# A change to a kernel

A Trainium2 kernel in raw Bass. Each change is traced through the code before it is run; then its result is given, and at the end why.

## The inputs

From the reference program:

~~~python
kernel_name = 'mk_vit_tower_postln_d1_tok_img1024_r4_a9d4b1'
~~~

The reference program's inputs, by name, type and shape:

~~~text
x: float32 [64, 3, 96, 96]
L0_tok_g1: float32 [768]
L0_tok_b1: float32 [768]
L0_tok_W_mlp: float32 [768, 256]
L0_tok_b_mlp: float32 [256]
L0_tok_g2: float32 [256]
L0_tok_b2: float32 [256]
L0_attn_w_qkv: float32 [256, 768]
L0_attn_w_o: float32 [256, 256]
L0_attn_log_xi: float32 [16]
L0_ffn_gate_w: float32 [64, 256]
L0_ffn_gate_bias: float32 [64]
L0_ffn_eg_w: float32 [64, 128, 256]
L0_ffn_eu_w: float32 [64, 128, 256]
L0_ffn_ed_w: float32 [64, 256, 128]
L0_ffn_sg_w: float32 [256, 256]
L0_ffn_su_w: float32 [256, 256]
L0_ffn_sd_w: float32 [256, 256]
~~~

## The kernel

This version passes the check below. Parts that the changes do not touch are left out, as marked.

~~~python
from contextlib import ExitStack
import concourse.bass as bass
from concourse import mybir
F32 = mybir.dt.float32
U32 = mybir.dt.uint32
I32 = mybir.dt.int32
ALU = mybir.AluOpType
ACT = mybir.ActivationFunctionType
AX = mybir.AxisListType
ENG = mybir.EngineType
P = 128
IMAGES, SEQ = 64, 36
TOK = IMAGES * SEQ
TILES = TOK // P
PATCH = 768
PC = PATCH // P
D = 256
DC = D // P
HEADS, DH = 16, 16
HALF = HEADS // 2
CI = 8
CHUNKS = IMAGES // CI
CT = CI * SEQ
PAIRS = CI // 2
QP = 64 + SEQ
TRI = 3
GROUPS = -(-HEADS // TRI)
SETUP = PAIRS
VW = DH + 1
EXPERTS, INTER = 64, 128
NGROUP, TOPG, TOPK = 8, 4, 6
SHARED = 256
TOK_EPS = -1e-05
LN_EPS = 1e-05
MASKED = -1e30
# ... lines 36 to 42 stand in the diff
E_TILES = -(-((TOK * TOPK + EXPERTS * (P - 1)) // P) // SUMS) * SUMS
W_SLOTS = 8
T_OFF, T_EXPERT, T_SLOT, T_LOAD, T_COLS = 0, 1, 2, 3, 4
CONST_AT = {}
_n = 0
for _name, _w in (("ident", P), ("k_heads", HALF), ("v_heads", HEADS), ("cos", SEQ), ("sin", SEQ),
                  ("causal", SEQ), ("dist", SEQ), ("decays", HEADS), ("experts", EXPERTS), ("groups", NGROUP),
                  ("before", P), ("ones", P), ("region", EXPERTS), ("tile", 2), ("pad_row", ROW)):
    CONST_AT[_name] = (_n, _w)
    _n += _w
CONST_W = _n
SHARED_W = 2 * HALF * CT + CI * D + CI * HEADS * VW + 4 * CT
HEAD_ORDER = [h for h in range(HEADS) if h >> 1 & 1] + [h for h in range(HEADS) if not h >> 1 & 1]
def wait(eng, sem, value):
    if isinstance(value, int) and value <= 0:
        return
    eng.wait_ge(sem, value)
# ... lines 60 to 68 left out
def walk(eng, tiles, steps, slots=2, peel=0, begin=None):
    lag = max(l for _, l in steps)
    head = max(peel, slots * -(-(slots + lag) // slots))
    loops = (tiles - head) // slots
    def at(s, base, first, last):
        for step, l in steps:
            slot = (s - l) % slots
            visit = base + (s - l - slot) // slots
            if first and visit < 0 or last and visit * slots + slot >= tiles:
                continue
            step(visit * slots + slot, visit, slot)
    for s in range(head):
        at(s, 0, True, False)
    with eng.Fori(head // slots, head // slots + loops) as visit:
        if begin:
            begin(visit)
        for s in range(slots):
            at(s, visit, False, False)
    for s in range(head + slots * loops, tiles + lag):
        at(s, 0, False, True)
def program(nc, patches, w_tok, rows, b1_col, g1_col, w_q, w_k, w_qs, w_ks, w_v, w_o, gate_w, log_xi,
# ... lines 90 to 96 left out
    with ExitStack() as ctx:
        def sb(name, shape, dt=F32):
            return ctx.enter_context(nc.sbuf_tensor(name, shape, dt))
        def sem(name):
            return ctx.enter_context(nc.semaphore(name))
        banks = [ctx.enter_context(nc.psum_tensor(f"bank{i}", [P, 512], F32)) for i in range(8)]
        cst = sb("cst", [P, CONST_W])
        k_of = {n: cst[:, a:a + w] for n, (a, w) in CONST_AT.items()}
        ident = k_of["ident"]
        wt = sb("wt", [P, PC, D])
        wtg = sb("wtg", [P, PC, D])
        g1s = sb("g1s", [P, PC])
        b1s = sb("b1s", [P, PC])
        brow = sb("brow", [P, 3 * D + EXPERTS])
        tok_bias = sb("tok_bias", [P, D])
        g2b, b2b = brow[:, D:2 * D], brow[:, 2 * D:3 * D]
        gate_b = brow[:, 3 * D:]
        wq, wk, wqs, wks = sb("wq", [P, DC, D]), sb("wk", [P, DC, D]), sb("wqs", [P, DC, P]), sb("wks", [P, DC, P])
        wv, wo = sb("wv", [P, DC, D]), sb("wo", [P, DC, D])
        gw = sb("gw", [P, DC, EXPERTS])
        wsh = sb("wsh", [P, DC, 2 * SHARED])
# ... lines 118 to 120 left out
        minus_half = sb("minus_half", [P, 1])
        hT = sb("hT", [P, DC, TOK])
        big = ctx.enter_context(ExitStack())
        names = ("steps_settled pool_settled pe_settled sp_settled consts_in weights_in tok_w_in small_in late_in "
                 "half_set wtg_ready bias_mm tok_bias_ready xi_exp xi_rec bias_set "
                 "x_stats x_var x_rstd x_normed x_turned xT_out tok_mm "
                 "h_sum h_stats h_var h_rstd h_normed h_scaled h_ready h_turned hT_out v_mm v_out "
                 "qk_mm k_mul q_mul k_rot q_rot kexp_out q_out v_masked p_zero "
                 "scores_mm biased maxed shifted exped p_turned pT_act pT_dve pv_mm sum_inv attended "
                 "a_turned aT_out wo_mm r_sum r_stats r_var r_rstd h2_ready h2_turned h2T_out "
                 "gate_mm gate_sig score route_steps "
                 "top_inv h2_copied chosen ranked place "
                 "rows_ready counted counts_start zeros_set ids_made kept_h2 "
                 "tab slots_set table_set table_out table_in ends_out pads_out pads_out_pool sums_zeroed "
                 "sh_up_mm sh_silu sh_act sh_down_mm sh_added "
                 "x_turned_e xT_out_e meta up_mm silu act_ready act_turned actT_out down_mm y_ready "
                 "f_pairs f_first f_pool f_sum f_stats f_var f_rstd f_ready").split()
        S = {n: sem(n) for n in names}
        x_in, h_stored, v_stored = ([sem(f"{n}{u}") for u in range(A_SLOTS)] for n in ("x_in", "h_stored", "v_stored"))
        vrep_in, a_stored = [sem(f"vrep_in{r}") for r in range(PAIRS)], [sem(f"a_stored{u}") for u in range(2)]
        a_in, h_in = ([sem(f"{n}{u}") for u in range(2)] for n in ("a_in", "h_in"))
# ... lines 142 to 156 stand in the diff
        def carve(start, shape, letters):
            size = 1
            for n in shape:
                size *= n
            flat = shared[:, start:start + size]
# ... lines 162 to 171 stand in the diff
        vbd, _n = carve(_n, [PAIRS, 2, HEADS, VW], "r i h w")
        tmp, _n = carve(_n, [4, CT], "n t")
        assert _n <= SHARED_W
        sc = sb("sc", [P, 2, HEADS, SEQ])
        mx = sb("mx", [P, 2, HEADS])
        pr = sb("pr", [P, 2, HEADS * SEQ])
        pT = sb("pT", [P, 2, GROUPS, P])
        si = sb("si", [P, 2, HEADS])
        ao = sb("ao", [P, 2, D])
        ai = sb("ai", [P, 2, D])
        hi = sb("hi", [P, 2, D])
        aT = sb("aT", [P, 2, DC, P])
        h2Ts = sb("h2Ts", [P, 2, DC, P])
        h2 = sb("h2", [P, 2, D])
        dsp = sb("dsp", [P, 2, TOPK, ROW])
# ... lines 187 to 200 left out
        ids = sb("ids", [P, TILES], U32)
        zeros = sb("zeros", [P, D])
        acc = sb("acc", [P, TILES, D])
        kexp = [kexp0, acc[:, :, :].rearrange("p t d -> p (t d)")[:, 0:2 * HALF * CT].rearrange("p (a h t) -> p a h t", a=2, h=HALF)]
        sha, _n = carve(W_SLOTS * 3 * D, [SHARED // P, 2, 3 * P], "m a n")
# ... lines 206 to 212 left out
        moe, _n = carve(0, [W_SLOTS, 3 * D], "w n")
        xe = sb("xe", [P, SUMS, ROW])
        xeT = sb("xeT", [P, 2, DC, P])
        meta = sb("meta", [P, SUMS, 2])
        ids2 = sb("ids2", [P, SUMS], U32)
        sg = sb("sg", [P, 2, INTER])
        ae = sb("ae", [P, 2, INTER])
        aeT = sb("aeT", [P, 2, P])
        ye = sb("ye", [P, SUMS, D])
        si4, _n = carve(0, [E_SLOTS, SUMS, D], "u k d")
        assert _n <= SHARED_W
        of, _n = carve(_n, [E_SLOTS, D], "u d")
        block = ctx.enter_context(nc.Block())
        def rows_of(dram, t):
            return dram[bass.ds(t * P, P), :] if not isinstance(t, int) else dram[t * P:(t + 1) * P, :]
        def part_of(dram, t, rows):
            return dram[bass.ds(t * rows, rows), :] if not isinstance(t, int) else dram[t * rows:(t + 1) * rows, :]
        def cols_of(ap, t):
# ... lines 231 to 238 stand in the diff
            with eng.Fori(first // 4, past // 4) as e:
                _, some_ends = nc.values_load_multi_w_load_instructions(
                    ends[0:1, bass.ds(4 * e, 4)], engines=(engine,), min_val=0, max_val=SPARE - P,
                    skip_runtime_bounds_check_because="an expert has at most TOK rows in its region of TOK + P")
                for end in some_ends:
                    eng.dma_start(sent[bass.ds(end, P), :], k_of["pad_row"]).then_inc(S[signal], 16)
        def table_row(n):
            return table[0:1, n * T_COLS:(n + 1) * T_COLS] if isinstance(n, int) else table[0:1, bass.ds(n * T_COLS, T_COLS)]
        BLOCKS = TILES // 3
        @block.sync
        def _(sp):
            sp.dma_start(cst[:, :], consts).then_inc(S["consts_in"], 16)
            sp.dma_start(g1s[:, :], g1_col).then_inc(S["tok_w_in"], 16)
            sp.dma_start(b1s[:, :], b1_col).then_inc(S["tok_w_in"], 16)
            sp.dma_start(wt[:, :, :], w_tok).then_inc(S["tok_w_in"], 16)
            sp.dma_start(brow[:, :], rows.to_broadcast([P, 3 * D + EXPERTS])).then_inc(S["small_in"], 16)
            sp.dma_start(xi[:, :], log_xi.to_broadcast([P, HEADS])).then_inc(S["small_in"], 16)
            def load_x(t, n, u):
                wait(sp, S["x_turned"], t - A_SLOTS + 1)
                sp.dma_start(xs[:, u, :], rows_of(patches, t)).then_inc(x_in[u], 16)
# ... lines 259 to 274 stand in the diff
                for c in range(TRI):
                    sp.dma_start(vrep[c * SEQ:(c + 1) * SEQ, u % PAIRS, :, :],
                                 part_of(v_dram, t, 2 * SEQ).rearrange("(i k) d -> k i d", k=SEQ)).then_inc(vrep_in[u % PAIRS], 16)
            def zero_sums(t, n, u):
                rows = SUMS * (TOK + P) // (IMAGES // 2)
                sp.dma_start(part_of(sums, t, rows).rearrange("(t p) d -> p t d", t=4),
                             zeros[0:rows // 4, :].rearrange("p (a d) -> p a d", a=1).to_broadcast([rows // 4, 4, D])).then_inc(S["sums_zeroed"], 16)
            def store_a(t, n, u):
                sp.wait_ge(S["attended"], t + 1)
                for i in range(2):
                    sp.dma_start(part_of(a_dram, 2 * t + i, SEQ), ao[64 * i:64 * i + SEQ, u % 2, :]).then_inc(a_stored[u % 2], 16)
            walk_pairs(sp, [(load_v, 0), (zero_sums, 0), (store_a, SETUP + 2)])
            for u in range(2):
                sp.wait_ge(a_stored[u], 16 * 2 * CHUNKS * PAIRS // 2)
            def load_c(t, n, u):
# ... lines 290 to 293 left out
            walk(sp, TILES, [(load_c, 0)])
            sp.wait_ge(S["ends_out"], 1)
            for u in range(2):
                sp.wait_ge(rows_sent[u], 16 * TOPK * (TILES // 2))
# ... lines 298 to 315 left out
            walk(sp, E_TILES, [(load_e, 0)], SUMS, peel=W_SLOTS)
            for k in range(SUMS):
                sp.wait_ge(y_added[k], 16 * (E_TILES // SUMS))
            def load_sums(t, n, u):
                wait(sp, S["f_sum"], t - E_SLOTS + 1)
                each = sums.rearrange("(k n) d -> n k d", k=SUMS)
                rows = each[bass.ds(t * P, P), :, :] if not isinstance(t, int) else each[t * P:(t + 1) * P, :, :]
                sp.dma_start(si4[:, u, :, :], rows).then_inc(sums_in[u], 16)
            walk(sp, TILES, [(load_sums, 0)], E_SLOTS)
            for u in range(E_SLOTS):
                sp.wait_ge(o_stored[u], 16 * in_slot(u))
        @block.gpsimd
        def _(pool):
            pool.memset(minus_half[:, :], -0.5).then_inc(S["half_set"], 1)
            pool.memset(pr[:, :, :], 0.0).then_inc(S["p_zero"], 1)
            pool.memset(zeros[:, :], 0.0).then_inc(S["zeros_set"], 1)
# ... lines 332 to 341 stand in the diff
                pool.wait_ge(S["h_normed"], t + 1)
# ... lines 343 to 352 stand in the diff
            pool.tensor_copy(vbd[0:TRI * SEQ, :, :, :, DH].rearrange("p r i h -> p (r i) h"),
                             v_mask.rearrange("p (a h) -> p a h", a=1).to_broadcast([TRI * SEQ, CI, HEADS]))
            def mask_v(t, n, u):
                r = u % PAIRS
                pool.wait_ge(vrep_in[r], 16 * TRI * (2 * n + u // PAIRS + 1))
                wait(pool, S["pv_mm"], t - PAIRS + 1)
                for i in range(2):
                    last = pool.tensor_tensor(
                        vbd[0:TRI * SEQ, r, i, :, 0:DH], vrep[0:TRI * SEQ, r, i, :].rearrange("p (h d) -> p h d", h=HEADS),
                        v_mask.rearrange("p (h a) -> p h a", a=1).to_broadcast([TRI * SEQ, HEADS, DH]), ALU.mult)
                last.then_inc(S["v_masked"], 1)
            def shift(t, n, u):
                pool.wait_ge(S["maxed"], t + 1)
                pool.tensor_tensor(sc[0:QP, u % 2, :, :], sc[0:QP, u % 2, :, :],
                                   mx[0:QP, u % 2, :].rearrange("p (h a) -> p h a", a=1).to_broadcast([QP, HEADS, SEQ]),
                                   ALU.subtract).then_inc(S["shifted"], 1)
# ... lines 369 to 376 left out
            walk(pool, TILES, [(power("r_var", "r_rstd", ve, rs), 1), (send, 5)])
            pool.wait_ge(S["ends_out"], 1)
            for u in range(2):
                pool.wait_ge(rows_sent[u], 16 * TOPK * (TILES // 2))
# ... lines 381 to 390 left out
            def add_y(n, v, u):
                pool.wait_ge(S["y_ready"], n + 1)
                wait(pool, y_added[u], 16 * v)
                settled(pool, S["pool_settled"])
                pool.indirect_dma_start(sums, bass.IndirectOffsetOnAxis(ap=ids2[:, u:u + 1], axis=0),
                                        ye[:, u, :], None, compute_op=ALU.add).then_inc(y_added[u], 16)
            pool.wait_ge(S["sums_zeroed"], 16 * (IMAGES // 2))
            walk(pool, E_TILES, [(meta_out, 1), (add_y, 4)], SUMS)
            def f_pool(t, n, u):
                pool.wait_ge(sums_in[u], 16 * (n + 1))
                pool.tensor_tensor(si4[:, u, 2, :], si4[:, u, 2, :], si4[:, u, 3, :], ALU.add).then_inc(S["f_pool"], 1)
            walk(pool, TILES, [(f_pool, 0), (power("f_var", "f_rstd", ve, rs), 1)], E_SLOTS)
        @block.scalar
        def _(act):
            act.wait_ge(S["small_in"], 32)
# ... lines 406 to 428 stand in the diff
                c, k_out = 2 * n + u // PAIRS, kexp[u // PAIRS]
                if u % PAIRS == 1:
                    act.wait_ge(S["k_rot"], c + 1)
                    wait(act, S["scores_mm"], (c - 1) * PAIRS)
                    for h in range(HALF):
                        last = act.activation(k_out[:, 0, h, :], krot[:, :], ACT.Copy, scale=k_of["k_heads"][:, h:h + 1])
                    last.then_inc(S["kexp_out"], 1)
                if u % PAIRS == 3:
                    act.wait_ge(S["qk_mm"], 3 * c + 3)
                    for h in range(HALF):
                        act.activation(k_out[:, 1, h, :], banks[7][:, 0:CT], ACT.Copy, scale=k_of["k_heads"][:, h:h + 1])
                    act.activation(qT[:, u // PAIRS, 1, :], banks[6][:, 0:CT], ACT.Copy).then_inc(S["q_out"], 1)
            def exps(t, n, u):
                act.wait_ge(S["shifted"], t + 1)
                wait(act, S["p_turned"], t - 1)
                act.activation(pr[0:QP, u % 2, :], sc[0:QP, u % 2, :, :], ACT.Exp).then_inc(S["exped"], 1)
            def pT_out(t, n, u):
                act.wait_ge(S["p_turned"], t + 1)
                wait(act, S["pv_mm"], t - 1)
                act.activation(pT[0:TRI * SEQ, u % 2, 0:4, 0:QP], banks[2][0:TRI * SEQ, 0:4 * QP].rearrange("p (g q) -> p g q", g=4),
                               ACT.Copy).then_inc(S["pT_act"], 1)
            walk_pairs(act, [(spread_k, 0), (pT_out, SETUP + 1), (exps, SETUP)])
            def aT_out(t, n, u):
                act.wait_ge(S["a_turned"], t + 1)
                wait(act, S["wo_mm"], t - 1)
                act.activation(aT[:, u, :, :], banks[0][:, 0:D], ACT.Copy).then_inc(S["aT_out"], 1)
            def h2T_out(t, n, u):
                act.wait_ge(S["h2_turned"], t + 1)
                wait(act, S["gate_mm"], t - 1)
                turned = banks[2][:, 0:D].rearrange("p (c k) -> p c k", c=DC)
                act.activation(h2Ts[:, u, :, :], turned, ACT.Copy)
                act.activation(cols_of(hT, t), turned, ACT.Copy).then_inc(S["h2T_out"], 1)
# ... lines 461 to 464 left out
            def keep_h2(t, n, u):
                act.wait_ge(S["h2_ready"], t + 1)
                act.activation(at(acc, t), h2[:, u, :], ACT.Copy).then_inc(S["kept_h2"], 1)
            def copy_h2(t, n, u):
                act.wait_ge(S["kept_h2"], t + 1)
                wait(act, rows_sent[u], 16 * TOPK * n)
                row = acc[:, bass.ds(t, 1), :] if not isinstance(t, int) else acc[:, t:t + 1, :]
                act.activation(dsp[:, u, :, 0:D], row.to_broadcast([P, TOPK, D]), ACT.Copy).then_inc(S["h2_copied"], 1)
            walk(act, TILES, [(h2T_out, 2), (aT_out, 0), (keep_h2, 2), (gate_out, 2), (copy_h2, 4)])
# ... lines 474 to 479 left out
            def xeT_out(n, v, u):
                act.wait_ge(S["x_turned_e"], n + 1)
                wait(act, S["up_mm"], n - 1)
                act.activation(xeT[:, u % 2, :, :], banks[u % 2][:, 0:D], ACT.Copy).then_inc(S["xT_out_e"], 1)
# ... lines 484 to 487 left out
            def aeT_out(n, v, u):
                act.wait_ge(S["act_turned"], n + 1)
                wait(act, S["down_mm"], n - 1)
                act.activation(aeT[:, u % 2, :], banks[4 + u % 2][:, 0:P], ACT.Copy).then_inc(S["actT_out"], 1)
            walk(act, E_TILES, [(silu, 2), (aeT_out, 3), (xeT_out, 0)], SUMS)
# ... lines 493 to 495 left out
            walk(act, TILES, [(store_o, 0)], E_SLOTS)
        @block.vector
        def _(dve):
            dve.wait_ge(S["tok_w_in"], 48)
            for c in range(PC):
                last = dve.tensor_scalar(wtg[:, c, :], wt[:, c, :], g1s[:, c:c + 1], None, ALU.mult)
            last.then_inc(S["wtg_ready"], 1)
            dve.wait_ge(S["small_in"], 32)
            dve.wait_ge(S["bias_mm"], 1)
            dve.tensor_tensor(tok_bias[:, :], banks[7][:, 0:D], brow[:, 0:D], ALU.add).then_inc(S["tok_bias_ready"], 1)
            dve.wait_ge(S["tok_bias_ready"], 1)
            dve.wait_ge(S["xi_exp"], 1)
            dve.wait_ge(S["consts_in"], 16)
            dve.reciprocal(xi[:, :], xi[:, :]).then_inc(S["xi_rec"], 1)
            dve.wait_ge(S["xi_rec"], 1)
            dve.tensor_tensor(xi[:, :], xi[:, :], k_of["decays"], ALU.mult).then_inc(S["xi_rec"], 1)
            dve.wait_ge(S["xi_rec"], 2)
            for h in range(HEADS):
# ... lines 514 to 553 stand in the diff
                return ap.rearrange("p (i k) -> p i k", i=CI)
            def rotate(t, n, u):
                c = 2 * n + u // PAIRS
                if u % PAIRS > 1:
                    return
                table = ("cos", "sin")
                mul, done, out = (("k_mul", "k_rot", krot[:, :]), ("q_mul", "q_rot", qT[:, u // PAIRS, 0, :]))[u % PAIRS]
                part = tmp[:, 2 * (u % PAIRS):2 * (u % PAIRS) + 2, :]
                dve.wait_ge(S["qk_mm"], 3 * c + 1 + u % PAIRS)
                wait(dve, S[done], c)
                for k in range(2):
                    dve.tensor_tensor(images(part[:, k, :]), images(banks[6 + k][:, 0:CT]), per_image(k_of[table[k]]), ALU.mult).then_inc(S[mul], 1)
                dve.wait_ge(S[mul], 2 * c + 2)
                if u % PAIRS == 0:
                    wait(dve, S["kexp_out"], c)
                else:
                    wait(dve, S["scores_mm"], (c - 1) * PAIRS)
                dve.tensor_tensor(out, part[:, 0, :], part[:, 1, :], ALU.add).then_inc(S[done], 1)
            def soft(t, n, u):
                dve.wait_ge(S["scores_mm"], t + 1)
                wait(dve, S["exped"], t - 1)
                for half in range(2):
                    last = dve.scalar_tensor_tensor(
# ... lines 577 to 579 left out
                        op0=ALU.mult, op1=ALU.add)
# ... lines 581 to 588 left out
            def divide(t, n, u):
# ... lines 590 to 594 left out
                dve.tensor_tensor(ao[0:QP, u % 2, :].rearrange("p (h d) -> p h d", h=HEADS), o[:, :, 0:DH],
                                  si[0:QP, u % 2, :].rearrange("p (h a) -> p h a", a=1).to_broadcast([QP, HEADS, DH]),
                                  ALU.mult).then_inc(S["attended"], 1)
            walk_pairs(dve, [(soft, SETUP), (rotate, 0), (pT_out, SETUP + 1), (divide, SETUP + 2)])
            def r_sum(t, n, u):
                dve.wait_ge(S["wo_mm"], t + 1)
                dve.wait_ge(h_in[u], 16 * (n + 1))
                dve.tensor_tensor(hl[:, u, :], banks[1][:, 0:D], hi[:, u, :], ALU.add).then_inc(S["r_sum"], 1)
            r_bn, r_aggr, r_eps = norm_steps(lambda u: [hl[:, u, :]], st2, mv2, ve, LN_EPS, "r_stats", "r_var")
# ... lines 604 to 606 left out
            def r_norm(t, n, u):
# ... lines 608 to 610 left out
                dve.tensor_scalar(h2[:, u, :], hl[:, u, :], mv2[:, u, 0:1], rs[:, u, :], ALU.subtract, ALU.mult).then_inc(S["h2_ready"], 1)
# ... lines 612 to 618 left out
            def add_bias(t, n, u):
                dve.wait_ge(S["gate_sig"], t + 1)
                dve.tensor_tensor(rt[:, u, 1, :], rt[:, u, 0, :], gate_b, ALU.add).then_inc(S["score"], 1)
# ... lines 622 to 636 left out
            def group_mask(t, n, u):
                after(4, t)
                dve.tensor_reduce(gm[:, u, 0, :], geq[:, u, :, :].rearrange("p j g -> p g j"), AX.X, ALU.add).then_inc(S["route_steps"], 1)
            def mask_scores(t, n, u):
                after(5, t)
                dve.tensor_tensor(by_group(rt[:, u, 2, :]), by_group(rt[:, u, 1, :]), beside(gm[:, u, 0, :], 2, [NGROUP, EXPERTS // NGROUP]),
                                  ALU.mult).then_inc(S["route_steps"], 1)
# ... lines 644 to 651 left out
            def top_sum(t, n, u):
                after(7, t)
                dve.tensor_reduce(tsum[:, u, 0:1], t8[:, u, 0:TOPK], AX.X, ALU.add).then_inc(S["route_steps"], 1)
# ... lines 655 to 658 left out
            def top_eps(t, n, u):
                after(9, t)
                dve.tensor_scalar(tsum[:, u, 1:2], tsum[:, u, 0:1], 1e-8, None, ALU.add).then_inc(S["top_inv"], 1)
            def choose(t, n, u):
                after(10, t)
                wait(dve, S["ranked"], t - 1)
                dve.tensor_reduce(chosen[:, u, :], teq[:, u, :, :].rearrange("p j g -> p g j"), AX.X, ALU.add).then_inc(S["chosen"], 1)
# ... lines 666 to 668 left out
            def count(t, n, u):
                dve.wait_ge(S["ranked"], t + 1)
                dve.tensor_tensor(place[:, u, :], banks[4 + u][:, 0:EXPERTS], counts[:, u, :], ALU.add).then_inc(S["place"], 1)
                dve.tensor_tensor(counts[:, 1 - u, :], banks[4 + u][:, EXPERTS:2 * EXPERTS], counts[:, u, :], ALU.add).then_inc(S["counted"], 1)
            def place_all(t, n, u):
                dve.wait_ge(S["place"], 4 * t + 1)
                dve.wait_ge(S["counted"], t + 1)
                dve.tensor_tensor(place[:, u, :], place[:, u, :], k_of["region"], ALU.add).then_inc(S["place"], 1)
            def place_chosen(t, n, u):
                dve.wait_ge(S["place"], 4 * t + 2)
                dve.tensor_tensor(tpl[:, u, :, :], teq[:, u, :, :], beside(place[:, u, :], 1, [TOPK, EXPERTS]), ALU.mult).then_inc(S["place"], 1)
            def place_sum(t, n, u):
                dve.wait_ge(S["place"], 4 * t + 3)
                dve.tensor_reduce(dest[:, u, :], tpl[:, u, :, :], AX.X, ALU.add).then_inc(S["place"], 1)
            def finish_rows(t, n, u):
# ... lines 684 to 686 left out
                i = ids[:, t:t + 1] if isinstance(t, int) else ids[:, bass.ds(t, 1)]
                dve.tensor_copy(dsp[:, u, :, D + 1].bitcast(U32), i.to_broadcast([P, TOPK]))
                dve.tensor_scalar(dsp[:, u, :, D], t8[:, u, 0:TOPK], tsum[:, u, 0:1], None, ALU.mult)
# ... lines 690 to 692 left out
            walk(dve, TILES, [(r_sum, 1), (add_bias, 3), (r_start, 1), (group_max, 3), (r_aggr, 1), (group_top, 3), (r_eps, 1),
# ... lines 694 to 696 left out
            def shared_out(b):
                for m in range(SHARED // P):
# ... lines 699 to 701 left out
                    dve.tensor_tensor(sha[:, m, 1, :], sha[:, m, 0, :], banks[2 * m + 1][:, 0:3 * P], ALU.mult).then_inc(S["sh_act"], 1)
                dve.wait_ge(S["sh_down_mm"], b + 1)
                for c in range(3):
                    tile = 3 * b + c
                    last = dve.tensor_tensor(acc[:, tile, :], banks[4 + 2 * (b % 2) + c // 2][:, (c % 2) * D:(c % 2 + 1) * D], acc[:, tile, :], ALU.add)
# ... lines 707 to 714 left out
            then(dve.tensor_tensor(begin, cnt, k_of["region"], ALU.add))
            then(dve.tensor_copy(ends[:, :], begin[0:1, :]))
            dve.sem_inc(S["ends_out"], 1)
            dve.wait_ge(S["kept_h2"], TILES)
            then(dve.tensor_scalar(tiles, cnt, float(P - 1), None, ALU.add))
# ... lines 720 to 723 left out
            then(dve.tensor_tensor_scan(until, tiles, tiles, 0.0, ALU.add, ALU.bypass))
            then(dve.tensor_tensor(start, until, tiles, ALU.subtract))
            for b in range(2):
# ... lines 727 to 730 left out
                then(dve.tensor_reduce(v[0], part[0], AX.X, ALU.add))
                then(dve.tensor_tensor(part[1], part[0], tiles, ALU.mult))
                then(dve.tensor_reduce(v[1], part[1], AX.X, ALU.add))
                then(dve.scalar_tensor_tensor(out=part[2], in0=start, scalar=n, in1=some, op0=ALU.is_le, op1=ALU.mult))
                then(dve.tensor_reduce(v[2], part[2], AX.X, ALU.add))
                then(dve.scalar_tensor_tensor(out=part[3], in0=start, scalar=n, in1=some, op0=ALU.is_equal, op1=ALU.mult))
                then(dve.tensor_reduce(v[3], part[3], AX.X, ALU.add))
                then(dve.tensor_tensor(v[4], n, v[1], ALU.subtract))
                then(dve.tensor_scalar(v[4], v[4], float(P), None, ALU.mult))
                then(dve.tensor_scalar(v[5], v[0], float(CAP), None, ALU.mult))
                then(dve.tensor_tensor(v[4], v[4], v[5], ALU.add))
# ... lines 742 to 753 left out
            def act_out(n, v, u):
                dve.wait_ge(S["silu"], n + 1)
                wait(dve, S["act_turned"], n - 1)
                dve.tensor_tensor(ae[:, u % 2, :], sg[:, u % 2, :], banks[2 + u % 2][:, INTER:2 * INTER], ALU.mult).then_inc(S["act_ready"], 1)
            def y_out(n, v, u):
# ... lines 759 to 761 left out
                dve.tensor_scalar(ids2[:, u:u + 1], meta[:, u, 1:2].bitcast(U32), u * (TOK + P), None, ALU.add)
                dve.tensor_scalar(ye[:, u, :], banks[6 + u % 2][:, 0:D], meta[:, u, 0:1], None, ALU.mult).then_inc(S["y_ready"], 1)
            walk(dve, E_TILES, [(act_out, 2), (y_out, 4)], SUMS)
            dve.wait_ge(S["sh_added"], BLOCKS)
            def f_pairs(t, n, u):
                dve.wait_ge(sums_in[u], 16 * (n + 1))
                dve.tensor_tensor(si4[:, u, 0, :], si4[:, u, 0, :], si4[:, u, 1, :], ALU.add).then_inc(S["f_pairs"], 1)
            def f_first(t, n, u):
                dve.wait_ge(S["f_pairs"], t + 1)
                dve.tensor_tensor(hl[:, u % 2, :], at(acc, t), si4[:, u, 0, :], ALU.add).then_inc(S["f_first"], 1)
            def f_sum(t, n, u):
                dve.wait_ge(S["f_first"], t + 1)
                dve.wait_ge(S["f_pool"], t + 1)
                dve.tensor_tensor(hl[:, u % 2, :], hl[:, u % 2, :], si4[:, u, 2, :], ALU.add).then_inc(S["f_sum"], 1)
            f_bn, f_aggr, f_eps = norm_steps(lambda u: [hl[:, u % 2, :]], st2, mv2, ve, LN_EPS, "f_stats", "f_var")
            def f_start(t, n, u):
                dve.wait_ge(S["f_sum"], t + 1)
                f_bn(t, n, u)
            def f_norm(t, n, u):
# ... lines 781 to 787 stand in the diff
            for c in range(PC):
                last = pe.matmul(banks[7][:, 0:D], b1s[:, c:c + 1].to_broadcast([P, P]), wt[:, c, :], start=(c == 0), stop=(c == PC - 1))
            last.then_inc(S["bias_mm"], 1)
            pe.wait_ge(S["wtg_ready"], 1)
            pe.wait_ge(S["consts_in"], 16)
            def turn_x(t, n, u):
                pe.wait_ge(S["x_normed"], t + 1)
                wait(pe, S["xT_out"], t)
                for c in range(PC):
                    last = pe.transpose(banks[c // 3][:, (c % 3) * P:(c % 3 + 1) * P], xs[:, u, c * P:(c + 1) * P], ident)
# ... lines 798 to 823 stand in the diff
            pe.wait_ge(S["xT_out"], TILES)
            def project_qk(t, n, u):
                c, r = 2 * n + u // PAIRS, u % PAIRS
                if r == 3:
                    return
                if r == 0:
                    wait(pe, S["q_out"], c)
                else:
                    pe.wait_ge(S[("k_mul", "q_mul")[r - 1]], 2 * c + 2)
                for b, w, half in (((6, wk, 0), (7, wks, 0)), ((6, wq, 0), (7, wqs, 0)), ((6, wq, 1), (7, wk, 1)))[r]:
                    for d in range(DC):
                        tokens = hT[:, d, c * CT:(c + 1) * CT] if isinstance(c, int) else hT[:, d, bass.ds(c * CT, CT)]
                        last = pe.matmul(banks[b][:, 0:CT], w[:, d, half * P:(half + 1) * P], tokens, start=(d == 0), stop=(d == DC - 1))
                last.then_inc(S["qk_mm"], 1)
            def scores(t, n, u):
# ... lines 839 to 850 left out
            def turn(t, n, u):
# ... lines 852 to 854 left out
                for g in range(GROUPS):
                    w = min(TRI, HEADS - TRI * g) * SEQ
                    b, k = (2, g) if g < 4 else (3, g - 4)
                    last = pe.transpose(banks[b][0:w, k * QP:(k + 1) * QP], pr[0:QP, u % 2, g * TRI * SEQ:g * TRI * SEQ + w], ident[0:QP, 0:QP])
# ... lines 859 to 878 left out
            def turn_a(t, n, u):
                pe.wait_ge(a_in[u], 16 * (n + 1))
                wait(pe, S["aT_out"], t)
                for c in range(DC):
                    last = pe.transpose(banks[0][:, c * P:(c + 1) * P], ai[:, u, c * P:(c + 1) * P], ident)
                last.then_inc(S["a_turned"], 1)
            def project(t, n, u):
                pe.wait_ge(S["aT_out"], t + 1)
                wait(pe, S["r_sum"], t)
                for c in range(DC):
                    last = pe.matmul(banks[1][:, 0:D], aT[:, u, c, :], wo[:, c, :], start=(c == 0), stop=(c == DC - 1))
                last.then_inc(S["wo_mm"], 1)
            def turn_h2(t, n, u):
                pe.wait_ge(S["h2_ready"], t + 1)
                wait(pe, S["h2T_out"], t)
                for c in range(DC):
                    last = pe.transpose(banks[2][:, c * P:(c + 1) * P], h2[:, u, c * P:(c + 1) * P], ident)
                last.then_inc(S["h2_turned"], 1)
            def gate(t, n, u):
                pe.wait_ge(S["h2T_out"], t + 1)
                wait(pe, S["gate_sig"], t)
                for c in range(DC):
                    last = pe.matmul(banks[3][:, 0:EXPERTS], h2Ts[:, u, c, :], gw[:, c, :], start=(c == 0), stop=(c == DC - 1))
# ... lines 902 to 907 left out
            walk(pe, TILES, [(rank, 4), (turn_h2, 2), (turn_a, 0), (gate, 2), (project, 0)])
            pe.wait_ge(S["h2T_out"], TILES)
            pe.wait_ge(S["gate_sig"], TILES)
            pe.wait_ge(S["counted"], TILES)
# ... lines 912 to 919 left out
            for b in range(BLOCKS):
                for m in range(SHARED // P):
                    wait(pe, S["sh_act"], 2 * b + m - 1)
                    for up in range(2):
                        for c in range(DC):
                            w = (up * (SHARED // P) + m) * P
                            last = pe.matmul(banks[2 * m + up][:, 0:3 * P], wsh[:, c, w:w + P], hT[:, c, b * 3 * P:(b + 1) * 3 * P],
                                             start=(c == 0), stop=(c == DC - 1))
# ... lines 928 to 934 left out
            def turn_xe(n, v, u):
                pe.wait_ge(rows_in[u], 16 * (v + 1))
                wait(pe, S["xT_out_e"], n - 1)
                for c in range(DC):
                    last = pe.transpose(banks[u % 2][:, c * P:(c + 1) * P], xe[:, u, c * P:(c + 1) * P], ident)
                last.then_inc(S["x_turned_e"], 1)
            of_tiles = {}
            def load_slots(v):
                settled(pe, S["pe_settled"])
                _, slots = nc.values_load_multi_w_load_instructions(
                    slot_row[0:1, bass.ds((v - 1) * SUMS, 2 * SUMS)], engines=(ENG.PE,), min_val=0, max_val=W_SLOTS - 1,
                    skip_runtime_bounds_check_because=CLAMPED)
                of_tiles.update({k - SUMS: slot for k, slot in enumerate(slots)})
            def weights(n, place, cols):
                if isinstance(n, int):
# ... lines 950 to 954 left out
            def up(n, v, u):
# ... lines 956 to 959 left out
                for c in range(DC):
                    last = pe.matmul(banks[2 + u % 2][:, 0:2 * INTER], xeT[:, u % 2, c, :], w[:, c * 2 * INTER:(c + 1) * 2 * INTER],
                                     start=(c == 0), stop=(c == DC - 1))
                last.then_inc(S["up_mm"], 1)
            def turn_act(n, v, u):
                pe.wait_ge(S["act_ready"], n + 1)
                wait(pe, S["actT_out"], n - 1)
                pe.transpose(banks[4 + u % 2][:, 0:P], ae[:, u % 2, :], ident).then_inc(S["act_turned"], 1)
# ... lines 968 to 971 left out
            walk(pe, E_TILES, [(up, 2), (turn_act, 3), (turn_xe, 0), (down, 4)], SUMS, begin=load_slots)
def shape_constants():
# ... lines 974 to 979 left out
    put("ident", p == np.arange(P)[None])
# ... lines 981 to 1004 left out
def kernel(**inputs):
# ... lines 1006 to 1009 left out
    def chunks(w):
        return np.ascontiguousarray(w.reshape(w.shape[0] // P, P, -1).transpose(1, 0, 2))
    x = g["x"]
    b, ch, hh, ww = x.shape
    patches = x.reshape(b, ch, hh // 16, 16, ww // 16, 16).transpose(0, 2, 4, 3, 5, 1).reshape(TOK, PATCH)
# ... lines 1015 to 1020 left out
    up = np.concatenate([eg, eu], axis=2).reshape(EXPERTS, DC, P, 2 * INTER).transpose(0, 2, 1, 3).reshape(EXPERTS, P, 2 * D)
    w_moe = np.concatenate([up, ed], axis=2)
    arrays = {
        "patches": patches, "w_tok": chunks(g["L0_tok_W_mlp"]),
        "rows": np.concatenate([g["L0_tok_b_mlp"], g["L0_tok_g2"], g["L0_tok_b2"], g["L0_ffn_gate_bias"]])[None],
        "b1_col": g["L0_tok_b1"].reshape(PC, P).T, "g1_col": g["L0_tok_g1"].reshape(PC, P).T,
# ... lines 1027 to 1033 left out
    for name, a in arrays.items():
        arrays[name] = np.ascontiguousarray(a)
        aps[name] = nc.dram_tensor(name, a.shape, mybir.dt.from_np(a.dtype), kind="ExternalInput").ap()
# ... lines 1037 to 1040 left out
~~~

## The check

Each version is built for the chip and then run in the instruction-level simulator with its race detector on. The run must end, and the outputs must be finite and agree with the reference within bounds. A version can fail by a data race, a semaphore race, a deadlock, NaN or inf, wrong values, a read of memory that it has not written, or a refusal by the build. The simulator fills memory that was never written with NaN and refuses most reads of bytes that still belong to an earlier tile.

## Change 1, to the kernel above

~~~diff
--- before.py
+++ after.py
@@ -36,7 +36,7 @@
 ROW = D + 2
 CAP = TOK + P
 SPARE = EXPERTS * CAP
-A_SLOTS = 4
+A_SLOTS = 3
 SUMS = 4
 POOL_PADS = 20
 E_SLOTS = 4
@@ -142,15 +142,15 @@
         o_stored, sums_in = ([sem(f"{n}{u}") for u in range(E_SLOTS)] for n in ("o_stored", "sums_in"))
         rows_sent = [sem(f"rows_sent{u}") for u in range(2)]
         w_in, rows_in, y_added = ([sem(f"{n}{u}") for u in range(SUMS)] for n in ("w_in", "rows_in", "y_added"))
-        hl = sb("hl", [P, 2, D])
-        st2 = sb("st2", [P, 2, 6])
-        mv2 = sb("mv2", [P, 2, 2])
-        ve = sb("ve", [P, 2, 1])
-        rs = sb("rs", [P, 2, 1])
-        st = sb("st", [P, 2, 2, 6])
-        mv = sb("mv", [P, 2, 2])
-        ve2 = sb("ve2", [P, 2, 1])
-        rs2 = sb("rs2", [P, 2, 1])
+        hl = sb("hl", [P, A_SLOTS, D])
+        st2 = sb("st2", [P, A_SLOTS, 6])
+        mv2 = sb("mv2", [P, A_SLOTS, 2])
+        ve = sb("ve", [P, A_SLOTS, 1])
+        rs = sb("rs", [P, A_SLOTS, 1])
+        st = sb("st", [P, A_SLOTS, 2, 6])
+        mv = sb("mv", [P, A_SLOTS, 2])
+        ve2 = sb("ve2", [P, A_SLOTS, 1])
+        rs2 = sb("rs2", [P, A_SLOTS, 1])
         qT = sb("qT", [P, 2, 2, CT])
         krot = sb("krot", [P, CT])
         shared = sb("shared", [P, SHARED_W])
@@ -162,10 +162,10 @@
             names = letters.split()
             return flat.rearrange(f"p ({letters}) -> p {letters}", **dict(zip(names[1:], shape[1:]))), start + size
         xs, _n = carve(0, [A_SLOTS, PATCH], "u n")
-        xT, _n = carve(_n, [2, PC, P], "u c n")
+        xT, _n = carve(_n, [A_SLOTS, PC, P], "u c n")
         hs, _n = carve(_n, [A_SLOTS, D], "u n")
         vs, _n = carve(_n, [A_SLOTS, D], "u n")
-        hTs, _n = carve(_n, [2, DC, P], "u c n")
+        hTs, _n = carve(_n, [A_SLOTS, DC, P], "u c n")
         assert _n <= SHARED_W
         kexp0, _n = carve(0, [2, HALF, CT], "a h t")
         vrep, _n = carve(_n, [PAIRS, 2, D], "r i d")
@@ -231,8 +231,10 @@
             return ap[:, :, bass.ds(t * P, P)] if not isinstance(t, int) else ap[:, :, t * P:(t + 1) * P]
         def at(ap, t):
             return ap[:, bass.ds(t, 1), :].rearrange("p a b -> p (a b)") if not isinstance(t, int) else ap[:, t, :]
+        def third(bank, u):
+            return banks[bank + u // 2][:, (u % 2) * D:(u % 2 + 1) * D]
         def in_slot(u):
-            return (TILES - u + 3) // 4
+            return (TILES - u + E_SLOTS - 1) // E_SLOTS
         def walk_pairs(eng, steps):
             walk(eng, IMAGES // 2, steps, 2 * PAIRS)
         def pads_out(eng, engine, first, past, signal):
@@ -259,16 +261,16 @@
                 if isinstance(t, int) and t == 1:
                     for dst, src in ((wv, w_v), (wq, w_q), (wk, w_k), (wqs, w_qs), (wks, w_ks)):
                         sp.dma_start(dst[:, :, :], src).then_inc(S["weights_in"], 16)
-                if isinstance(t, int) and t == A_SLOTS:
+                if isinstance(t, int) and t == 2 * A_SLOTS:
                     for dst, src in ((wo, w_o), (gw, gate_w), (wsh, w_shared), (dsh, d_shared)):
                         sp.dma_start(dst[:, :, :], src).then_inc(S["late_in"], 16)
             def store_h(t, n, u):
                 sp.wait_ge(S["h_ready"], t + 1)
                 sp.dma_start(rows_of(h_dram, t), hs[:, u, :]).then_inc(h_stored[u], 16)
-            walk(sp, TILES, [(load_x, 0), (store_h, 3)], A_SLOTS)
+            walk(sp, TILES, [(load_x, 0), (store_h, 4)], A_SLOTS)
             for u in range(A_SLOTS):
-                sp.wait_ge(v_stored[u], 16 * in_slot(u))
-                sp.wait_ge(h_stored[u], 16 * in_slot(u))
+                sp.wait_ge(v_stored[u], 16 * (TILES // A_SLOTS))
+                sp.wait_ge(h_stored[u], 16 * (TILES // A_SLOTS))
             sp.wait_ge(S["zeros_set"], 1)
             def load_v(t, n, u):
                 wait(sp, S["v_masked"], t - PAIRS + 1)
@@ -332,10 +334,10 @@
             pool.memset(counts[:, 0, :], 0.0).then_inc(S["counts_start"], 1)
             pool.iota(ids[:, :], [[P, TILES]], base=0, channel_multiplier=1).then_inc(S["ids_made"], 1)
             pool.wait_ge(S["half_set"], 1)
-            def power(name_in, name_out, src, dst):
+            def power(name_in, name_out, src, dst, slots=2):
                 def step(t, n, u):
                     pool.wait_ge(S[name_in], t + 1)
-                    pool.tensor_tensor(dst[:, u % 2, :], src[:, u % 2, :], minus_half[:, :], ALU.pow).then_inc(S[name_out], 1)
+                    pool.tensor_tensor(dst[:, u % slots, :], src[:, u % slots, :], minus_half[:, :], ALU.pow).then_inc(S[name_out], 1)
                 return step
             pool.wait_ge(S["small_in"], 32)
             def h_affine(t, n, u):
@@ -343,10 +345,10 @@
                 wait(pool, h_stored[u], 16 * n)
                 wait(pool, S["h_turned"], t - A_SLOTS + 1)
                 settled(pool, S["pool_settled"])
-                pool.tensor_tensor(hs[:, u, :], hl[:, u % 2, :], g2b, ALU.mult).then_inc(S["h_scaled"], 1)
+                pool.tensor_tensor(hs[:, u, :], hl[:, u, :], g2b, ALU.mult).then_inc(S["h_scaled"], 1)
                 pool.wait_ge(S["h_scaled"], t + 1)
                 pool.tensor_tensor(hs[:, u, :], hs[:, u, :], b2b, ALU.add).then_inc(S["h_ready"], 1)
-            walk(pool, TILES, [(power("x_var", "x_rstd", ve, rs), 0), (power("h_var", "h_rstd", ve2, rs2), 2), (h_affine, 2)], A_SLOTS)
+            walk(pool, TILES, [(power("x_var", "x_rstd", ve, rs, A_SLOTS), 0), (power("h_var", "h_rstd", ve2, rs2, A_SLOTS), 3), (h_affine, 3)], A_SLOTS)
             v_mask = k_of["v_heads"][0:TRI * SEQ, :]
             pool.wait_ge(S["consts_in"], 16)
             pool.wait_ge(vrep_in[0], 16 * TRI)
@@ -406,23 +408,23 @@
             act.activation(xi[:, :], xi[:, :], ACT.Exp).then_inc(S["xi_exp"], 1)
             def x_out(t, n, u):
                 act.wait_ge(S["x_turned"], t + 1)
-                wait(act, S["tok_mm"], t - 1)
+                wait(act, S["tok_mm"], t - A_SLOTS + 1)
                 for c in range(2):
-                    last = act.activation(xT[:, u % 2, 3 * c:3 * c + 3, :], banks[c][:, 0:3 * P], ACT.Copy)
+                    last = act.activation(xT[:, u, 3 * c:3 * c + 3, :], banks[c][:, 0:3 * P], ACT.Copy)
                 last.then_inc(S["xT_out"], 1)
             def hT_out(t, n, u):
                 act.wait_ge(S["h_turned"], t + 1)
-                wait(act, S["v_mm"], t - 1)
-                turned = banks[4 + u % 2][:, 0:D].rearrange("p (c k) -> p c k", c=DC)
-                act.activation(hTs[:, u % 2, :, :], turned, ACT.Copy)
+                wait(act, S["v_mm"], t - A_SLOTS + 1)
+                turned = third(4, u).rearrange("p (c k) -> p c k", c=DC)
+                act.activation(hTs[:, u, :, :], turned, ACT.Copy)
                 act.activation(cols_of(hT, t), turned, ACT.Copy).then_inc(S["hT_out"], 1)
             def v_out(t, n, u):
                 act.wait_ge(S["v_mm"], t + 1)
                 wait(act, v_stored[u], 16 * n)
-                act.activation(vs[:, u, :], banks[6 + u % 2][:, 0:D], ACT.Copy).then_inc(S["v_out"], 1)
+                act.activation(vs[:, u, :], third(6, u), ACT.Copy).then_inc(S["v_out"], 1)
                 act.wait_ge(S["v_out"], t + 1)
                 act.dma_start(rows_of(v_dram, t), vs[:, u, :]).then_inc(v_stored[u], 16)
-            walk(act, TILES, [(hT_out, 3), (v_out, 4), (x_out, 0)], A_SLOTS)
+            walk(act, TILES, [(hT_out, 4), (v_out, 5), (x_out, 0)], A_SLOTS)
             act.wait_ge(S["consts_in"], 16)
             act.wait_ge(S["p_zero"], 1)
             def spread_k(t, n, u):
@@ -514,40 +516,40 @@
                 last = dve.scalar_tensor_tensor(out=bias[:, h, :], in0=k_of["dist"], scalar=xi[:, h:h + 1],
                                                 in1=k_of["causal"], op0=ALU.mult, op1=ALU.add)
             last.then_inc(S["bias_set"], 1)
-            def norm_steps(srcs, stats, mean_var, var_eps, eps, s_stats, s_var):
+            def norm_steps(srcs, stats, mean_var, var_eps, eps, s_stats, s_var, slots=2):
                 def bn(t, n, u):
                     parts = srcs(u)
                     for k, src in enumerate(parts):
-                        last = dve.bn_stats(stats[:, u % 2, k, :] if len(parts) > 1 else stats[:, u % 2, :], src)
+                        last = dve.bn_stats(stats[:, u % slots, k, :] if len(parts) > 1 else stats[:, u % slots, :], src)
                     last.then_inc(S[s_stats], 1)
                 def aggregate(t, n, u):
                     dve.wait_ge(S[s_stats], 2 * t + 1)
                     settled(dve, S["steps_settled"])
-                    both = stats[:, u % 2]
-                    dve.bn_aggr(mean_var[:, u % 2, :], both.rearrange("p a b -> p (a b)") if len(both.shape) > 2 else both).then_inc(S[s_stats], 1)
+                    both = stats[:, u % slots]
+                    dve.bn_aggr(mean_var[:, u % slots, :], both.rearrange("p a b -> p (a b)") if len(both.shape) > 2 else both).then_inc(S[s_stats], 1)
                 def add_eps(t, n, u):
                     dve.wait_ge(S[s_stats], 2 * t + 2)
-                    dve.tensor_scalar(var_eps[:, u % 2, :], mean_var[:, u % 2, 1:2], eps, None, ALU.add).then_inc(S[s_var], 1)
+                    dve.tensor_scalar(var_eps[:, u % slots, :], mean_var[:, u % slots, 1:2], eps, None, ALU.add).then_inc(S[s_var], 1)
                 return bn, aggregate, add_eps
-            x_bn, x_aggr, x_eps = norm_steps(lambda u: [xs[:, u, 0:PATCH // 2], xs[:, u, PATCH // 2:]], st, mv, ve, TOK_EPS, "x_stats", "x_var")
-            h_bn, h_aggr, h_eps = norm_steps(lambda u: [hl[:, u % 2, :]], st2, mv2, ve2, TOK_EPS, "h_stats", "h_var")
+            x_bn, x_aggr, x_eps = norm_steps(lambda u: [xs[:, u, 0:PATCH // 2], xs[:, u, PATCH // 2:]], st, mv, ve, TOK_EPS, "x_stats", "x_var", A_SLOTS)
+            h_bn, h_aggr, h_eps = norm_steps(lambda u: [hl[:, u, :]], st2, mv2, ve2, TOK_EPS, "h_stats", "h_var", A_SLOTS)
             def x_start(t, n, u):
                 dve.wait_ge(x_in[u], 16 * (n + 1))
                 x_bn(t, n, u)
             def x_norm(t, n, u):
                 dve.wait_ge(S["x_rstd"], t + 1)
-                dve.tensor_scalar(xs[:, u, :], xs[:, u, :], mv[:, u % 2, 0:1], rs[:, u % 2, :], ALU.subtract, ALU.mult).then_inc(S["x_normed"], 1)
+                dve.tensor_scalar(xs[:, u, :], xs[:, u, :], mv[:, u, 0:1], rs[:, u, :], ALU.subtract, ALU.mult).then_inc(S["x_normed"], 1)
             def h_sum(t, n, u):
                 dve.wait_ge(S["tok_mm"], t + 1)
-                wait(dve, S["h_scaled"], t - 1)
-                dve.tensor_tensor(hl[:, u % 2, :], banks[2 + u % 2][:, 0:D], tok_bias[:, :], ALU.add).then_inc(S["h_sum"], 1)
+                wait(dve, S["h_scaled"], t - A_SLOTS + 1)
+                dve.tensor_tensor(hl[:, u, :], third(2, u), tok_bias[:, :], ALU.add).then_inc(S["h_sum"], 1)
             def h_start(t, n, u):
                 dve.wait_ge(S["h_sum"], t + 1)
                 h_bn(t, n, u)
             def h_norm(t, n, u):
                 dve.wait_ge(S["h_rstd"], t + 1)
-                dve.tensor_scalar(hl[:, u % 2, :], hl[:, u % 2, :], mv2[:, u % 2, 0:1], rs2[:, u % 2, :], ALU.subtract, ALU.mult).then_inc(S["h_normed"], 1)
-            walk(dve, TILES, [(x_start, 0), (h_sum, 2), (x_aggr, 0), (h_start, 2), (x_eps, 0), (h_aggr, 2), (h_eps, 2), (x_norm, 0), (h_norm, 2)], A_SLOTS)
+                dve.tensor_scalar(hl[:, u, :], hl[:, u, :], mv2[:, u, 0:1], rs2[:, u, :], ALU.subtract, ALU.mult).then_inc(S["h_normed"], 1)
+            walk(dve, TILES, [(x_start, 0), (h_sum, 3), (x_aggr, 0), (h_start, 3), (x_eps, 0), (h_aggr, 3), (h_eps, 3), (x_norm, 0), (h_norm, 3)], A_SLOTS)
             def per_image(ap):
                 return ap.rearrange("p (a k) -> p a k", a=1).to_broadcast([P, CI, SEQ])
             def images(ap):
@@ -781,7 +783,7 @@
                 dve.wait_ge(S["f_rstd"], t + 1)
                 wait(dve, o_stored[u], 16 * n)
                 dve.tensor_scalar(of[:, u, :], hl[:, u % 2, :], mv2[:, u % 2, 0:1], rs[:, u % 2, :], ALU.subtract, ALU.mult).then_inc(S["f_ready"], 1)
-            walk(dve, TILES, [(f_first, 1), (f_pairs, 0), (f_sum, 1), (f_norm, 2), (f_start, 1), (f_aggr, 1), (f_eps, 1)], E_SLOTS)
+            walk(dve, TILES, [(f_first, 1), (f_pairs, 0), (f_sum, 1), (f_start, 1), (f_norm, 2), (f_aggr, 1), (f_eps, 1)], E_SLOTS)
         @block.tensor
         def _(pe):
             pe.wait_ge(S["tok_w_in"], 48)
@@ -798,26 +800,26 @@
                 last.then_inc(S["x_turned"], 1)
             def tok(t, n, u):
                 pe.wait_ge(S["xT_out"], t + 1)
-                wait(pe, S["h_sum"], t - 1)
+                wait(pe, S["h_sum"], t - A_SLOTS + 1)
                 for c in range(PC):
-                    last = pe.matmul(banks[2 + u % 2][:, 0:D], xT[:, u % 2, c, :], wtg[:, c, :], start=(c == 0), stop=(c == PC - 1))
+                    last = pe.matmul(third(2, u), xT[:, u, c, :], wtg[:, c, :], start=(c == 0), stop=(c == PC - 1))
                 last.then_inc(S["tok_mm"], 1)
             def turn_h(t, n, u):
                 pe.wait_ge(S["h_ready"], t + 1)
-                wait(pe, S["hT_out"], t - 1)
+                wait(pe, S["hT_out"], t - A_SLOTS + 1)
                 for c in range(DC):
-                    last = pe.transpose(banks[4 + u % 2][:, c * P:(c + 1) * P], hs[:, u, c * P:(c + 1) * P], ident)
+                    last = pe.transpose(third(4, u)[:, c * P:(c + 1) * P], hs[:, u, c * P:(c + 1) * P], ident)
                 last.then_inc(S["h_turned"], 1)
             def values(t, n, u):
                 pe.wait_ge(S["hT_out"], t + 1)
-                wait(pe, S["v_out"], t - 1)
+                wait(pe, S["v_out"], t - A_SLOTS + 1)
                 if isinstance(t, int) and t == 0:
                     pe.wait_ge(S["weights_in"], 16 * 5)
                     pe.wait_ge(S["tok_bias_ready"], 1)
                 for c in range(DC):
-                    last = pe.matmul(banks[6 + u % 2][:, 0:D], hTs[:, u % 2, c, :], wv[:, c, :], start=(c == 0), stop=(c == DC - 1))
+                    last = pe.matmul(third(6, u), hTs[:, u, c, :], wv[:, c, :], start=(c == 0), stop=(c == DC - 1))
                 last.then_inc(S["v_mm"], 1)
-            walk(pe, TILES, [(turn_h, 3), (values, 4), (turn_x, 0), (tok, 1)], A_SLOTS)
+            walk(pe, TILES, [(turn_h, 4), (values, 5), (turn_x, 0), (tok, 1)], A_SLOTS)
             pe.wait_ge(S["hT_out"], TILES)
             pe.wait_ge(S["v_out"], TILES)
             pe.wait_ge(S["h_sum"], TILES)
~~~

### Trace

1. Hunks in order.
- `A_SLOTS` 4 to 3: `xs`, `hs`, `vs`, `x_in`, `h_stored`, `v_stored`, phase-A walks.
- `hl`, `st2`, `mv2`, `ve`, `rs`, `st`, `mv`, `ve2`, `rs2`: 2 to 3 slots.
- `xT`, `hTs` carved with 3 slots from `shared`.
- New `third(bank, u)`; `in_slot` written with `E_SLOTS`.
- Sync: late weights at t = 6; `store_h` lag 4; end counts `TILES // A_SLOTS`.
- Pool: `power` takes `slots`; `h_affine` reads `hl[:, u]`; lags 2 to 3.
- Act: `x_out`, `hT_out`, `v_out` use slot u and `third`; waits `t - 2`; lags 4, 5.
- DVE: `norm_steps` takes `slots`; `h_sum` reads `third(2, u)`; lags 3.
- DVE final walk: `f_start` moved before `f_norm`.
- PE: `tok`, `turn_h`, `values` write `third(2|4|6, u)`; waits `t - 2`; lags 4, 5.

2. Shapes. TILES = 18. `walk` with 3 slots: head = 3·ceil((3+lag)/3). Sync lag 4: head 9, 3 loops. PE and Act lag 5: head 9. DVE and Pool lag 3: head 6, 4 loops. t = 6 and t = 1 on Sync fall in the head, so both are ints and the weight loads are issued. `values` t = 0 is at s = 5, also an int. End counts: 18/3 = 6 stores per slot, 96 each. `in_slot` is (18-u+3)//4 as before.

3. Space. The carve is 2304 + 2304 + 768 + 768 + 768 = 6912. SHARED_W = 4608 + 2048 + 2176 + 1152 = 9984, so the assert holds. `hl` grows by 1 KiB; the SBUF total cannot be formed from the printed lines.

4. The map of `third`. u = 0: bank b, columns 0:256. u = 1: bank b, columns 256:512. u = 2: bank b+1, columns 0:256. Before, consecutive tiles alternated banks. Now tiles 3k and 3k+1 share one bank on all 128 partitions. The Trainium skill, "PSUM — Partial Sum Buffer", states that two engines on one bank and quadrant collide even at disjoint columns, so guards go by bank. Each of the three uses has to be tested for that.

5. `tok` against `h_sum`, banks 2 and 3. PE order at step s: `turn_h(s-4)`, `values(s-5)`, `turn_x(s)`, `tok(s-1)`. DVE order at s: `x_start(s)`, `h_sum(s-3)`, ..., `x_norm(s)`, `h_norm(s-3)`.
- `h_sum(0)` reads bank 2 at s = 3 after `wait_ge(S["tok_mm"], 1)`. `tok(1)` writes bank 2, columns 256:512, at PE s = 2, after `turn_x(2)`. Does DVE know `tok(1)` has finished?
- `x_start(3)` waits on `x_in[0]` for tile 3. `load_x(3)` waits `x_turned >= 3 - 3 + 1 = 1`, which is only `turn_x(0)`. That is before `tok(0)`.
- DVE's earlier waits in this walk are `x_in`, `x_stats` and `x_rstd`; Pool's `x_rstd` depends only on DVE's `x_var`. None reaches `tok(1)`.
- Does `tok(1)` come after `h_sum(0)` instead? Its waits are `xT_out >= 2` and `h_sum >= -1`, which `wait` drops. `turn_x(2)` waits `x_normed >= 3`, from DVE s = 2, before `h_sum(0)`.
- Neither direction is closed: `tok(1)` writing bank 2 and `h_sum(0)` reading bank 2 are unordered.

6. The same pair later. `h_sum(3)` at DVE s = 6 and `tok(4)` at PE s = 5. `tok(4)` waits `h_sum >= 2`, covering tiles 0 and 1. `x_start(6)` implies no PE work later than `turn_x(3)`. `h_norm(2)` brings only Pool's `h_rstd`. `h_sum(3)` waits `h_scaled >= 1`; `h_affine(0)` has no PE wait at t = 0. The pair stays open. The last case is `h_sum(15)` with `tok(16)`, which has `h_sum >= 14` only.
- The reverse pair: `tok(3)` (bank 2, low half, PE s = 4) against `h_sum(1)` (high half, DVE s = 4). `tok(3)` follows `turn_x(4)`, which waits `x_normed >= 5`; `x_norm(4)` is later than `h_sum(1)` on the DVE queue, so that wait closes it in practice.

7. `turn_h` against `hT_out`, banks 4 and 5. `hT_out(0)` reads bank 4 at Act s = 4. `turn_h(1)` writes bank 4 at the start of PE s = 5. Its waits: `h_ready >= 2`, `hT_out >= -1` (dropped). PE s = 4 ended with `tok(3)` waiting `xT_out >= 4`, which is `x_out(3)` at Act s = 3, before `hT_out(0)`. Through `h_ready`: `h_affine(1)` needs `h_normed >= 2`, DVE s = 4, which has no dependence on Act s = 4. `hT_out(0)` waits only `h_turned >= 1`. A second unordered pair on one bank.

8. `values` against `v_out`, banks 6 and 7. `v_out(0)` is at Act s = 5 after `hT_out(1)`. `values(1)` at PE s = 6 waits `hT_out >= 2`, the step just before `v_out(0)`, and `v_out >= -1`. `tok(4)` needed `x_out(4)`, Act s = 4. So `values(1)` may write bank 6 while `v_out(0)` reads it. A third pair. `values(2)` writes bank 7, after the `tok_bias_ready` wait at t = 0 has released that bank.

9. Accumulation flags. `start=(c == 0)` clears the bank's written bits, but each group runs whole on PE before the next group starts, and data outside the output is kept. No wrong sum arises from this.

10. SBUF slot reuse. `x_out(t)` waits `tok_mm >= t-2`, so tile t-3 is consumed. `hT_out` with `v_mm`, `h_sum` with `h_scaled`, and `h_affine` with `h_turned` use the same count. Each names tile t-3, the previous holder of slot u. `h_stored[u] >= 16n` and `v_stored[u] >= 16n` match the visit count.

11. Deadlock. Sync s: `load_x(s)` needs PE s-3; `store_h(s-4)` needs Pool s-1. DVE s needs Sync s, PE s-2 (`tok(s-3)`), and Pool s for `x_rstd` then `h_rstd`, in the order Pool issues them. Pool `h_affine(s-3)` needs `turn_h(s-6)` at PE s-2 and `store_h(s-6)`. PE s needs Pool s-1, Act s-1, DVE s, then Act s for `tok(s-1)`'s `x_out(s-1)` at Act s-1. Act s needs `turn_h(s-4)`, `values(s-5)`, `turn_x(s)`, none of which needs Act s. No cycle forms.

12. Final walk. At step s the order is now `f_start(s-1)`, `f_norm(s-2)`, `f_aggr(s-1)`. `f_start` writes `st2[(s-1)%2]` and reads `hl[(s-1)%2]`. `f_norm(s-2)` reads `hl`, `mv2`, `rs` at the other parity; E_SLOTS = 4 keeps the parity alternating. `f_first(s)` overwrites the `hl` slot of `f_norm(s-2)` in the next step; between them now lie `f_aggr` with `settled(dve, ...)`, `f_eps` and no `f_start`. The body of `settled` is left out. This comes far later than phase A in any case.

13. Weighing. The build should accept the operands: outputs of 256 fp32 stay inside one bank. The first fault met is step 5: `tok(1)` writes `third(2, 1)` while `h_sum(0)` reads `third(2, 0)`, both in bank 2, with no semaphore path either way. Steps 7 and 8 repeat it on banks 4 and 6, and each recurs every three tiles. Address-level reuse, counts and progress all close. The columns are disjoint, so a detector working purely by bytes would let it through, but the check names PSUM bank conflicts. The forecast is a data race in the form of a PSUM bank conflict.

Verdict before the run: it fails with a data race (chance of passing: 10 in 100).

### Result

The version failed with a data race.

~~~text
PsumBankConflict: PSUM bank conflict (core 0): DVE READ(bank2) and the earlier PE WRITE(bank2) both use PSUM bank 2, partitions 0-31, and nothing orders them: the earlier instruction is PE instruction #36 and engine DVE is only synchronized with PE instructions through #24.
Prior Instruction I-5207 :  PE Matmult out=[dt.float32@bank2_set+256:[[512, 128], [1, 256]]] in=[dt.float32@wtg_set+1280:[[1536, 128], [1, 256]], dt.float32@shared_set+3712:[[9984, 128], [1, 128]]] start_tensor_calc=False stop_tensor_calc=True tile_size=(128, 128) tile_position=(0, 0)  update:S[tok_mm]++1
Current Instruction I-3191 : DVE TensorTensor wait:S[tok_mm]>=1 out=[dt.float32@hl_set:[[768, 128], [1, 256]]] in=[dt.float32@bank2_set:[[512, 128], [1, 256]], dt.float32@tok_bias_set:[[256, 128], [1, 256]]] op=AluOpType.add  update:S[h_sum]++1
~~~

## Trying a fix

Step 5 found it: PE #36 is the last matmul of `tok(1)`, #24 the last of `tok(0)`, and `h_sum(0)` reads bank 2. The writer's wait must cover every earlier reader of its bank, also for steps 7 and 8; three tiles cannot alternate over two banks.

~~~diff
--- before.py
+++ after.py
@@ -234,4 +234,6 @@
         def third(bank, u):
             return banks[bank + u // 2][:, (u % 2) * D:(u % 2 + 1) * D]
+        def bank_free(t, u):
+            return t - (1, 0, 2)[u]
         def in_slot(u):
             return (TILES - u + E_SLOTS - 1) // E_SLOTS
@@ -801,5 +803,5 @@
             def tok(t, n, u):
                 pe.wait_ge(S["xT_out"], t + 1)
-                wait(pe, S["h_sum"], t - A_SLOTS + 1)
+                wait(pe, S["h_sum"], bank_free(t, u))
                 for c in range(PC):
                     last = pe.matmul(third(2, u), xT[:, u, c, :], wtg[:, c, :], start=(c == 0), stop=(c == PC - 1))
@@ -807,5 +809,5 @@
             def turn_h(t, n, u):
                 pe.wait_ge(S["h_ready"], t + 1)
-                wait(pe, S["hT_out"], t - A_SLOTS + 1)
+                wait(pe, S["hT_out"], bank_free(t, u))
                 for c in range(DC):
                     last = pe.transpose(third(4, u)[:, c * P:(c + 1) * P], hs[:, u, c * P:(c + 1) * P], ident)
@@ -813,5 +815,5 @@
             def values(t, n, u):
                 pe.wait_ge(S["hT_out"], t + 1)
-                wait(pe, S["v_out"], t - A_SLOTS + 1)
+                wait(pe, S["v_out"], bank_free(t, u))
                 if isinstance(t, int) and t == 0:
                     pe.wait_ge(S["weights_in"], 16 * 5)
~~~

Slot 1 now waits for tile t-1, slot 0 through t-2, slot 2 through t-3, so every earlier reader of the bank has finished. The new risk is deadlock. `tok(t)` may wait for `h_sum(t-1)` at DVE step t+2, whose `load_x(t+2)` needs only `turn_x(t-1)`; the Act waits reach only earlier PE work. SBUF slots stay three deep. A fault hidden behind the first remains possible. Chance of passing: 88 in 100.

The patched version passed the check.

The pass confirms that the bank conflict is gone and that no deadlock formed in the simulator; the patched version was not run on a chip. The patch cures the fault and keeps three SBUF slots, but slot 1 gives up overlap: its write waits for tile t-1's read. The changed waits were tested only together. The forecast's "needs only `turn_x(t-1)`" is false: `store_h(t-3)` precedes that load on Sync and needs `h_ready`.

## Why change 1 failed

The rule is in the Trainium skill, "PSUM — Partial Sum Buffer": two engines on one bank and quadrant need ordering, even at disjoint columns. The kernel before the change used `banks[2 + u % 2]` with `h_sum >= t - 1`, so neighbouring tiles had different banks and the wait named the bank's previous reader.

A chip is harmed as well when the accesses overlap: a collision error and wrong reads.

The trace in hindsight. Step 5, on the bank map of step 4, decided it. The result settles step 13's doubt: between two engines in PSUM the detector goes by bank and quadrant, not by bytes. Step 13 is false in "the check names PSUM bank conflicts": the check as printed lists data races and does not mention banks; only the message shows that a bank conflict counts as one.

Step 11 is false in "then Act s for `tok(s-1)`": `x_out(s-1)` is issued at Act s-1. Its finding of no cycle stands.

Step 6 closed `tok(3)` against `h_sum(1)` on DVE queue order, through `turn_x(4)`'s wait for `x_norm(4)`, and that closing stands. Step 12 stopped at the left-out body of `settled`, but the order does not rest on it: `f_eps` waits for the increment of `f_aggr(s-1)`, which is issued after `f_norm(s-2)` and before `f_first(s)`; the patched version keeps that reorder. The pairs of steps 7 and 8 were not reached by the failing run, so no message shows them.

To carry over. When a change packs pipeline slots into halves of one PSUM bank, check that accesses by different engines to one bank and quadrant are ordered, here each PE write against the other engine's read of the neighbouring slot. A wait for `t - slots + 1` reads covers only tiles through `t - slots`, and the neighbouring slot in the bank may hold a later one.
